# A change to a kernel

A Trainium2 kernel in raw Bass. Each change is traced through the code before it is run; then its result is given, and at the end why.

## The inputs

The reference program's inputs, by name, type and shape:

~~~text
x: float32 [16, 128, 128]
ctx_1024: float32 [16, 77, 128]
g_xattn: float32 [1]
g_ffn: float32 [1]
L0_xattn_Wq_c: float32 [128, 128]
L0_xattn_bq_c: float32 [128]
L0_xattn_Wk_s: float32 [128, 128]
L0_xattn_bk_s: float32 [128]
L0_xattn_Wv_s: float32 [128, 128]
L0_xattn_bv_s: float32 [128]
L0_xattn_Wq_s: float32 [128, 128]
L0_xattn_bq_s: float32 [128]
L0_xattn_Wk_c: float32 [128, 128]
L0_xattn_bk_c: float32 [128]
L0_xattn_Wv_c: float32 [128, 128]
L0_xattn_bv_c: float32 [128]
L0_xattn_Wg: float32 [128, 256]
L0_xattn_bg: float32 [128]
L0_ffn_gate_w: float32 [8, 128]
L0_ffn_gate_b: float32 [8]
L0_ffn_w0: float32 [8, 256, 128]
L0_ffn_b0: float32 [8, 256]
L0_ffn_w1: float32 [8, 256, 128]
L0_ffn_b1: float32 [8, 256]
L0_ffn_w2: float32 [8, 128, 256]
L0_ffn_b2: float32 [8, 128]
~~~

## The kernel

This version passes the check below.

~~~python
from contextlib import ExitStack
import concourse.bass as bass
from concourse import mybir
F32 = mybir.dt.float32
F32R = mybir.dt.float32r
BF16 = mybir.dt.bfloat16
I32 = mybir.dt.int32
ALU = mybir.AluOpType
ACT = mybir.ActivationFunctionType
AX = mybir.AxisListType.X
B = 16
L = 128
D = 128
S = 77
E = 8
H = 256
G = 2
NG = B // G
NQ = NG // 2
T = B * L
SCALE = 1.0 / float(D) ** 0.5
EPS = 1e-5
FAR = 1.0e30
LIST = T + L
NBLK = 2 * T // L + E - 1
NX = 8
FIRST = NX + 1
LOOPS = (NBLK - 2 - FIRST) // NX
IDLE = E - 1
ROW = D + 4
XS_ROWS = E * LIST + IDLE * L
Y_ROWS = 2 * T + (E + IDLE) * L
W_NAMES = ["Wq_c", "Wk_s", "Wq_s", "Wk_c", "Wv_s", "Wv_c", "WvT_s", "WvT_c", "WgT_1", "WgT_2"]
V_NAMES = ["bq_c", "bk_s", "bq_s", "bk_c", "bv_s", "bv_c", "bg", "g_x", "g_f"]
N_PACK = len(W_NAMES) * D + len(V_NAMES) + 2 * E
C_ID, C_IT, C_LT, C_UT, C_REV, C_BASE, C_JS, C_LIST = 0, 128, 256, 384, 392, 400, 408, 408 + NBLK
N_CONST = C_LIST + E
def flamingo_kernel(nc, x, ctx_in, wpack, w01, w2, b0, b1, b2, consts, dests, pads, out):
    xs = nc.dram_tensor("xs_lists", (XS_ROWS, ROW), F32).ap()
    ys = nc.dram_tensor("y_rows", (Y_ROWS, D), F32).ap()
    stack = ExitStack()
    with stack:
        def sb(name, shape, dt=F32):
            return stack.enter_context(nc.sbuf_tensor(name, shape, dt))
        def sem(name):
            return stack.enter_context(nc.semaphore(name))
        x_res = sb("x_res", [128, B, D])
        c_in = sb("c_in", [S, B, D])
        pack = sb("pack", [128, N_PACK])
        cst = sb("cst", [128, N_CONST])
        dest = sb("dest", [128, 2, B], I32)
        pad = sb("pad", [128, E + IDLE, ROW])
        pad_i = sb("pad_i", [128, E + IDLE])
        W = {n: pack[:, i * D:(i + 1) * D] for i, n in enumerate(W_NAMES)}
        V = {n: pack[:, len(W_NAMES) * D + i:len(W_NAMES) * D + i + 1] for i, n in enumerate(V_NAMES)}
        o = len(W_NAMES) * D + len(V_NAMES)
        gate_wT, gate_bB = pack[:, o:o + E], pack[:, o + E:o + 2 * E]
        ident = cst[:, C_ID:C_ID + 128]
        interpT = cst[0:S, C_IT:C_IT + L]
        A1T = sb("A1T", [128, D])
        A2T = sb("A2T", [128, D])
        U1 = sb("U1", [128, D])
        AG1T = sb("AG1T", [128, D])
        AG2T = sb("AG2T", [128, D])
        bq_rep = sb("bq_rep", [128, 2, D])
        vec = sb("vec", [128, 8])
        g1b, g2b, u2, k1s, k2s, bth, tgx, tgf = (vec[:, i:i + 1] for i in range(8))
        lt16 = sb("lt16", [128, 128], BF16)
        one16 = sb("one16", [128, 128], BF16)
        ones = sb("ones", [128, 8])
        stat = sb("stat", [128, 2, 2, G, 6])
        mv = sb("mv", [128, 2, 2, G, 2])
        var = sb("var", [128, 2, 2, G])
        rstd = sb("rstd", [128, 2, 2, G])
        halfn = sb("halfn", [128, G])
        xln = sb("xln", [128, B, D])
        tT = sb("tT", [128, 2, G * L + G * S])
        Gs = sb("Gs", [128, 2, 2, G * S])
        sr = sb("sr", [128, 2, 2 * G])
        mx = sb("mx", [128, 2, 2 * G])
        tot = sb("tot", [128, 2, 2 * G])
        nb = sb("nb", [128, 2, 2 * G])
        rs = sb("rs", [128, 2, 2 * G])
        rcp = sb("rcp", [128, 2, 2 * G])
        P1 = sb("P1", [128, 2, G, 128])
        P2 = sb("P2", [S, 2, G, 128])
        PT = sb("PT", [128, 2, 2, G, 128])
        TT = sb("TT", [128, 2, 2, G * L])
        s2c = sb("s2c", [128, 2, G * L])
        th = sb("th", [128, 2, G * L])
        dif = sb("dif", [128, 2, G * L])
        gd = sb("gd", [128, 2, G * L])
        mix = sb("mix", [128, 2, G * L])
        rows = sb("rows", [128, B, 2, ROW])
        x3T = sb("x3T", [128, 2, G * L])
        Q = 2 * G
        lg = sb("lg", [128, Q, E])
        lg2 = sb("lg2", [128, Q, E])
        m1 = sb("m1", [128, B])
        m2 = sb("m2", [128, B])
        eq = sb("eq", [128, Q, E])
        key = sb("key", [128, Q, E])
        km = sb("km", [128, Q])
        oh = sb("oh", [128, 2, Q, E])
        ohs = sb("ohs", [128, Q, E], BF16)
        ohq = sb("ohq", [128, E])
        acc = sb("acc", [128, NQ + 1, E], BF16)
        rk = sb("rk", [128, Q, E])
        prod = sb("prod", [128, 2, Q, E])
        pos = sb("pos", [128, NQ, 2, Q], I32)
        nrow = sb("nrow", [1, E])
        nrow_i = sb("nrow_i", [1, E], I32)
        nbk_i = sb("nbk_i", [E, 1], I32)
        nbk = sb("nbk", [E, 1])
        bcum = sb("bcum", [E, 1])
        cmp = sb("cmp", [E, NBLK])
        es = sb("es", [1, 2, NBLK])
        e_i = sb("e_i", [1, NBLK], I32)
        off = sb("off", [1, NBLK])
        r_i = sb("r_i", [1, NBLK], I32)
        wd = sb("wd", [128, 4, B])
        w01_f = sb("w01_f", [128, E, 2 * H])
        w01_h = sb("w01_h", [128, E, 2 * H], F32R)
        w01_l = sb("w01_l", [128, E, 2 * H], F32R)
        w2_f = sb("w2_f", [128, E, 2, D])
        b0_B = sb("b0_B", [128, E, H])
        b2_B = sb("b2_B", [128, E, D])
        b1_p = sb("b1_p", [128, E * H // 128])
        b1_r = sb("b1_r", [128, 2, E * H // 128])
        b1_3 = sb("b1_3", [128, 3, E * H // 128], BF16)
        b1_s = sb("b1_s", [3, E, H], BF16)
        xb = sb("xb", [128, NX, ROW])
        xh = sb("xh", [128, 2, 128], F32R)
        xl = sb("xl", [128, 2, 128], F32R)
        sl = sb("sl", [128, 2, H])
        hb = sb("hb", [128, 2, H])
        ab = sb("ab", [128, 2, H])
        aT = sb("aT", [128, 2, H])
        yb = sb("yb", [128, NX, D])
        yin = sb("yin", [128, NQ, 2, Q, D])
        o1 = sb("o1", [128, NQ, Q, D])
        bank = [stack.enter_context(nc.psum_tensor(f"bank{i}", [128, 512], F32)) for i in range(8)]
        s_pack, s_cst, s_dest, s_pad, s_w2, s_b0, s_b1, s_b2 = (
            sem("in_" + n) for n in "pack cst dest pad w2 b0 b1 b2".split())
        s_w01 = [sem(f"in_w01_{h}") for h in range(2)]
        s_x = [sem(f"in_x{q}") for q in range(NQ)]
        s_c = [sem(f"in_c{h}") for h in range(2)]
        s_setup = sem("setup_memsets")
        s_fold = sem("fold_products")
        s_folded = sem("folded_weights")
        s_var1, s_rstd1, s_xln = sem("var1"), sem("rstd1"), sem("xln")
        s_tp, s_tT, s_g, s_gs, s_sc = sem("xc_transposed"), sem("xc_T_in_sbuf"), sem("G_made"), sem("G_in_sbuf"), sem("scores")
        s_nb, s_exp, s_prob = sem("neg_max"), sem("exps"), sem("probs")
        s_pt, s_ptc, s_t, s_tt = sem("probs_T"), sem("probs_T_in_sbuf"), sem("t_products"), sem("t_in_sbuf")
        s_mixp, s_gate, s_mix, s_mT, s_x2 = sem("mix_products"), sem("gate_tanh"), sem("mix"), sem("mix_T"), sem("x2")
        s_var2, s_rstd2, s_rows = sem("var2"), sem("rstd2"), sem("rows_ready")
        s_x3p, s_x3T, s_lg = sem("x3_transposed"), sem("x3T_in_sbuf"), sem("logits")
        s_lgr = sem("logits_read")
        s_oh, s_rank, s_rkr, s_pos = sem("one_hots"), sem("ranks"), sem("ranks_read"), sem("positions")
        s_scat = sem("scattered")
        s_cnt, s_nrow, s_padw = sem("counts"), sem("counts_in_sbuf"), sem("pads_written")
        s_tab = sem("table_products")
        s_tabv = sem("table_steps")
        s_table = sem("tables_ready")
        s_wsp = sem("w01_hi")
        s_wsl = sem("w01_lo")
        s_b1s = sem("b1_split")
        s_b1r = sem("b1_rows")
        s_x0 = sem("in_x_first_group")
        s_padm = sem("pads_made")
        s_padz = sem("pads_zero")
        s_xb = [sem(f"block_in{b}") for b in range(NX)]
        s_sc2 = [sem(f"block_out{b}") for b in range(NX)]
        s_f1, s_f2, s_f3, s_f4, s_f5, s_f6 = (sem(n) for n in "blk_xT blk_hi blk_lo blk_h blk_silu blk_act".split())
        s_f6a = sem("blk_h0")
        s_f7, s_f8, s_f9, s_f10 = (sem(n) for n in "blk_aT blk_aT_in_sbuf blk_y blk_y_in_sbuf".split())
        s_seen = sem("block_seen")
        s_yin = [sem(f"y_in{q}") for q in range(NQ)]
        s_o1 = sem("first_choice_added")
        s_fin = sem("final_rows")
        s_out = sem("stored")
        s_wts = sem("choice_weights")
        s_v = sem("vector_step")
        s_a = sem("scalar_step")
        block = stack.enter_context(nc.Block())
        xv = x.rearrange("b l d -> l b d")
        cv = ctx_in.rearrange("b l d -> l b d")
        ov = out.rearrange("b l d -> l b d")
        yv = ys[0:2 * T, :].rearrange("(k b l) d -> l k b d", k=2, b=B)
        @block.sync
        def _(sp):
            x0 = x_res[:, 0:Q, :]
            sp.dma_start(x0[:, 0:G, :], xv[:, 0:G, :]).then_inc(s_x0, 16)
            sp.dma_start(pack[:, :], wpack).then_inc(s_pack, 16)
            sp.dma_start(c_in[:, 0:Q, :], cv[:, 0:Q, :]).then_inc(s_c[0], 16)
            sp.dma_start(x0[:, G:Q, :], xv[:, G:Q, :]).then_inc(s_x[0], 16)
            sp.dma_start(x_res[:, Q:2 * Q, :], xv[:, Q:2 * Q, :]).then_inc(s_x[1], 16)
            sp.dma_start(c_in[:, Q:B, :], cv[:, Q:B, :]).then_inc(s_c[1], 16)
            for q in range(2, NQ):
                sp.dma_start(x_res[:, q * Q:q * Q + Q, :], xv[:, q * Q:q * Q + Q, :]).then_inc(s_x[q], 16)
            sp.dma_start(w01_f[:, 0:E // 2, :], w01[:, 0:E // 2, :]).then_inc(s_w01[0], 16)
            sp.dma_start(w01_f[:, E // 2:E, :], w01[:, E // 2:E, :]).then_inc(s_w01[1], 16)
            sp.dma_start(w2_f[:, :, :, :], w2).then_inc(s_w2, 16)
            sp.dma_start(b0_B[:, :, :], b0.partition_broadcast(128)).then_inc(s_b0, 16)
            sp.dma_start(b2_B[:, :, :], b2.partition_broadcast(128)).then_inc(s_b2, 16)
            sp.wait_ge(s_b1s, 1)
            for n in range(3):
                sp.dma_start(b1_s[n:n + 1, :, :], b1_3[:, n, :]).then_inc(s_b1r, 16)
            sp.wait_ge(s_padm, 1)
            sp.dma_start(xs[E * LIST:XS_ROWS, :].rearrange("(i p) d -> p i d", p=L),
                         pad[:, E:E + IDLE, :]).then_inc(s_padw, 16)
            sp.wait_ge(s_nrow, 1)
            for e in range(E):
                n = sp.value_load(nrow_i[0:1, e:e + 1], min_val=0, max_val=T)
                sp.dma_start(xs[bass.ds(n + e * LIST, L), :], pad[:, e, :]).then_inc(s_padw, 16)
            sp.wait_ge(s_table, 1)
            sp.wait_ge(s_padw, 16 * (E + 1))
            sp.wait_ge(s_scat, 16 * 2 * B)
            def load_block(j, b):
                r = sp.value_load(r_i[0:1, bass.ds(j, 1)], min_val=0, max_val=XS_ROWS - L)
                sp.dma_start(xb[:, b, :], xs[bass.ds(r, L), :]).then_inc(s_xb[b], 16)
            for j in range(NX):
                load_block(j, j)
            with sp.Fori(0, NBLK // NX - 1) as i:
                for b in range(NX):
                    sp.wait_ge(s_sc2[b], 16 * (i + 1))
                    load_block(i * NX + (b + NX), b)
            for j in range(NBLK // NX * NX, NBLK):
                sp.wait_ge(s_sc2[j % NX], 16 * (j // NX))
                load_block(j, j % NX)
            for b in range(NX):
                sp.wait_ge(s_sc2[b], 16 * len(range(b, NBLK, NX)))
            for q in range(NQ):
                for k in range(2):
                    sp.dma_start(yin[:, q, k, :, :], yv[:, k, q * Q:q * Q + Q, :]).then_inc(s_yin[q], 16)
            for q in range(NQ):
                sp.wait_ge(s_fin, q + 1)
                sp.dma_start(ov[:, q * Q:q * Q + Q, :], x_res[:, q * Q:q * Q + Q, :]).then_inc(s_out, 16)
            sp.wait_ge(s_out, 16 * NQ)
        @block.gpsimd
        def _(pool):
            pool.memset(halfn[:, :], -0.5).then_inc(s_setup, 1)
            pool.memset(one16[:, :], 1.0).then_inc(s_setup, 1)
            pool.memset(ones[:, :], 1.0).then_inc(s_setup, 1)
            pool.memset(P1[:, :, :, S:128], 0.0).then_inc(s_setup, 1)
            pool.memset(acc[:, 0, :], 0.0).then_inc(s_setup, 1)
            pool.memset(sr[:, :, :], 0.0).then_inc(s_setup, 1)
            pool.memset(mx[:, :, :], 0.0).then_inc(s_setup, 1)
            pool.memset(rs[:, :, :], 1.0).then_inc(s_setup, 1)
            pool.wait_ge(s_setup, 8)
            def power(n, g, have, done):
                pool.wait_ge(have, g + 1)
                pool.tensor_tensor(rstd[:, n, g % 2, :], var[:, n, g % 2, :], halfn[:, :],
                                   ALU.pow).then_inc(done, 1)
            power(0, 0, s_var1, s_rstd1)
            pool.memset(pad[:, :, :], 0.0).then_inc(s_padz, 1)
            pool.wait_ge(s_pad, 16)
            pool.wait_ge(s_padz, 1)
            pool.tensor_copy(pad[:, :, D:D + 1].rearrange("p i a -> p (i a)"), pad_i[:, :]).then_inc(s_padm, 1)
            for i in range(NG + 3):
                g = i - 3
                if g >= 0:
                    power(1, g, s_var2, s_rstd2)
                if i + 1 < NG:
                    power(0, i + 1, s_var1, s_rstd1)
                if g >= 0:
                    if g % 2:
                        q = g // 2
                        pool.wait_ge(s_pos, q + 1)
                        pool.wait_ge(s_rows, g + 1)
                        for j in range(Q):
                            for k in range(2):
                                pool.indirect_dma_start(
                                    xs, bass.IndirectOffsetOnAxis(ap=pos[:, q, k, j:j + 1], axis=0),
                                    rows[:, q * Q + j, k, :], None).then_inc(s_scat, 16)
            def scatter(j, b):
                pool.wait_ge(s_f10, j + 1)
                pool.sem_inc(s_seen, 1)
                pool.indirect_dma_start(
                    ys, bass.IndirectOffsetOnAxis(ap=xb[:, b, D:D + 1].bitcast(I32), axis=0),
                    yb[:, b, :], None).then_inc(s_sc2[b], 16)
            with pool.Fori(0, NBLK // NX) as i:
                for b in range(NX):
                    scatter(i * NX + b, b)
            for j in range(NBLK // NX * NX, NBLK):
                scatter(j, j % NX)
        @block.scalar
        def _(act):
            act.dma_start(cst[:, :], consts).then_inc(s_cst, 16)
            act.dma_start(b1_p[:, :], b1).then_inc(s_b1, 16)
            act.dma_start(dest[:, :, :], dests).then_inc(s_dest, 16)
            act.dma_start(pad_i[:, :], pads).then_inc(s_pad, 16)
            act.wait_ge(s_cst, 16)
            act.activation(lt16[:, :], cst[:, C_LT:C_LT + 128], ACT.Copy).then_inc(s_folded, 1)
            act.wait_ge(s_pack, 16)
            act.activation(tgx, V["g_x"], ACT.Tanh).then_inc(s_folded, 1)
            act.activation(tgf, V["g_f"], ACT.Tanh).then_inc(s_folded, 1)
            act.wait_ge(s_fold, 1)
            for i, dst in enumerate((A1T, A2T, U1)):
                act.activation(dst[:, :], bank[0][:, i * D:i * D + D], ACT.Copy).then_inc(s_folded, 1)
            act.wait_ge(s_fold, 2)
            for i, dst in enumerate((AG1T, AG2T)):
                act.activation(dst[:, :], bank[1][:, i * D:i * D + D], ACT.Copy).then_inc(s_folded, 1)
            act.wait_ge(s_fold, 3)
            for i, (dst, sc) in enumerate(((g1b, 1.0), (g2b, 1.0), (u2, 1.0), (k1s, SCALE), (k2s, SCALE), (bth, 0.5))):
                ins = act.activation(dst, bank[2][:, i:i + 1], ACT.Copy, scale=sc)
                ins.then_inc(s_folded, 1)
            act.wait_ge(s_folded, 14)
            act.wait_ge(s_setup, 8)
            for p in range(2):
                for j in range(G):
                    act.activation(sr[:, p, j:j + 1], k1s, ACT.Copy).then_inc(s_folded, 1)
            def A2(g):
                act.wait_ge(s_tp, g + 1)
                if g >= 2:
                    act.wait_ge(s_sc, g - 1)
                act.activation(tT[:, g % 2, :], bank[0][:, 0:G * L + G * S], ACT.Copy).then_inc(s_tT, 1)
            def A4(g):
                p = g % 2
                act.wait_ge(s_g, g + 1)
                if g >= 2:
                    act.wait_ge(s_sc, g - 1)
                    act.wait_ge(s_nb, g - 1)
                act.activation(Gs[:, p, 0, :], bank[1][:, 0:G * S], ACT.Identity, bias=g1b).then_inc(s_gs, 1)
                act.activation(Gs[:, p, 1, :], bank[1][:, G * S:2 * G * S], ACT.Identity, bias=g2b).then_inc(s_gs, 1)
                act.activation(sr[0:S, p, G:2 * G], bank[1][0:S, 2 * G * S:2 * G * S + G], ACT.Identity,
                               bias=k2s[0:S, :], scale=SCALE).then_inc(s_gs, 1)
            def B2(g):
                p = g % 2
                act.wait_ge(s_nb, g + 1)
                if g >= 2:
                    act.wait_ge(s_pt, g - 1)
                for j in range(G):
                    act.activation(P1[:, p, j, 0:S], bank[2][:, j * S:j * S + S], ACT.Exp, bias=nb[:, p, j:j + 1],
                                   scale=SCALE, accum_out=rs[:, p, j:j + 1])
                for j in range(G):
                    ins = act.activation(P2[:, p, j, :], bank[2][0:S, 256 + j * L:256 + j * L + L], ACT.Exp,
                                         bias=nb[0:S, p, G + j:G + j + 1], scale=SCALE,
                                         accum_out=rs[0:S, p, G + j:G + j + 1])
                ins.then_inc(s_exp, 1)
            def B5(g):
                act.wait_ge(s_pt, g + 1)
                if g >= 2:
                    act.wait_ge(s_t, g - 1)
                act.activation(PT[:, g % 2, :, :, :].rearrange("p a b c -> p (a b c)"), bank[3][:, :],
                               ACT.Copy).then_inc(s_ptc, 1)
            def C2(g):
                p = g % 2
                act.wait_ge(s_mixp, g + 1)
                if g >= 2:
                    act.wait_ge(s_mix, g - 1)
                act.activation(s2c[:, p, :], bank[5][:, 256:512], ACT.Identity, bias=V["bv_c"])
                act.activation(th[:, p, :], bank[6][:, 0:256], ACT.Tanh, bias=bth, scale=0.5).then_inc(s_gate, 1)
            def D5(g):
                act.wait_ge(s_x3p, g + 1)
                if g >= 2:
                    act.wait_ge(s_lg, g - 1)
                act.activation(x3T[:, g % 2, :], bank[7][:, 0:256], ACT.Copy).then_inc(s_x3T, 1)
            for i in range(NG + 3):
                if i < NG:
                    A2(i)
                if 0 <= i - 2 < NG:
                    C2(i - 2)
                if i < NG:
                    A4(i)
                if 0 <= i - 1 < NG:
                    B5(i - 1)
                if 0 <= i - 3 < NG:
                    D5(i - 3)
                if i < NG:
                    B2(i)
                if i < NG:
                    if i == 0:
                        act.wait_ge(s_w01[0], 16)
                    if i == E // 2:
                        act.wait_ge(s_w01[1], 16)
                    act.activation(w01_h[:, i, :], w01_f[:, i, :], ACT.Copy).then_inc(s_wsp, 1)
            act.wait_ge(s_wts, 1)
            act.activation(wd[:, 1, :], wd[:, 0, :], ACT.Exp).then_inc(s_wts, 1)
            act.preload_act_table(ACT.Silu)
            def F2(j, p):
                act.wait_ge(s_f1, j + 1)
                act.activation(xh[:, p, :], bank[0 + p][:, 0:128], ACT.Copy).then_inc(s_f2, 1)
            def F5(j, p):
                act.wait_ge(s_f4, j + 1)
                act.activation(sl[:, p, :], bank[2 + p][:, H:2 * H], ACT.Silu).then_inc(s_f5, 1)
            def F8(j, p):
                act.wait_ge(s_f7, j + 1)
                act.activation(aT[:, p, :], bank[4 + p][:, 0:H], ACT.Copy).then_inc(s_f8, 1)
            def slot(k, u):
                if not isinstance(k, int) or 0 <= k - 1:
                    F8(k - 1, (u - 1) % 2)
                if not isinstance(k, int) or k + 3 < NBLK:
                    F2(k + 3, (u + 3) % 2)
                if not isinstance(k, int) or 0 <= k + 1 < NBLK:
                    F5(k + 1, (u + 1) % 2)
            for k in range(-3, FIRST):
                slot(k, k)
            with act.Fori(0, LOOPS) as i:
                for u in range(NX):
                    slot(i * NX + (u + FIRST), u + FIRST)
            for k in range(FIRST + LOOPS * NX, NBLK + 1):
                slot(k, k)
        @block.vector
        def _(dve):
            steps = [0]
            def link(ins):
                steps[0] += 1
                ins.then_inc(s_v, 1)
                dve.wait_ge(s_v, steps[0])
            def norm_stats(n, g, done):
                p = g % 2
                for j in range(G):
                    ins = dve.bn_stats(stat[:, n, p, j, :], x_res[:, G * g + j, :])
                link(ins)
                for j in range(G):
                    ins = dve.bn_aggr(mv[:, n, p, j, :], stat[:, n, p, j, :])
                link(ins)
                dve.tensor_scalar(var[:, n, p, :], mv[:, n, p, :, 1], EPS, None, ALU.add).then_inc(done, 1)
            def L1(g):
                dve.wait_ge(s_x0 if g == 0 else s_x[g // 2], 16)
                norm_stats(0, g, s_var1)
            def L2(g):
                p = g % 2
                dve.wait_ge(s_rstd1, g + 1)
                for j in range(G):
                    ins = dve.tensor_scalar(xln[:, G * g + j, :], x_res[:, G * g + j, :], mv[:, 0, p, j, 0:1],
                                            rstd[:, 0, p, j:j + 1], ALU.subtract, ALU.mult)
                ins.then_inc(s_xln, 1)
            def B1(g):
                p = g % 2
                dve.wait_ge(s_sc, g + 1)
                dve.wait_ge(s_gs, 3 * (g + 1))
                dve.tensor_reduce(mx[:, p, 0:G], bank[2][:, 0:G * S].rearrange("p (g s) -> p g s", g=G), AX, ALU.max)
                link(dve.tensor_reduce(mx[0:S, p, G:2 * G], bank[2][0:S, 256:512].rearrange("p (g s) -> p g s", g=G),
                                       AX, ALU.max))
                link(dve.scalar_tensor_tensor(tot[:, p, :], mx[:, p, :], SCALE, sr[:, p, :], ALU.mult, ALU.add))
                dve.tensor_tensor(nb[:, p, :], sr[:, p, :], tot[:, p, :], ALU.subtract).then_inc(s_nb, 1)
            def B3(g):
                p = g % 2
                dve.wait_ge(s_exp, g + 1)
                link(dve.reciprocal(rcp[:, p, :], rs[:, p, :]))
                for j in range(G):
                    dve.tensor_scalar(P1[:, p, j, 0:S], P1[:, p, j, 0:S], rcp[:, p, j:j + 1], None, ALU.mult)
                for j in range(G):
                    ins = dve.tensor_scalar(P2[:, p, j, :], P2[:, p, j, :], rcp[0:S, p, G + j:G + j + 1], None, ALU.mult)
                ins.then_inc(s_prob, 1)
            def B7(g):
                dve.wait_ge(s_t, g + 1)
                if g >= 2:
                    dve.wait_ge(s_mixp, g - 1)
                dve.tensor_copy(TT[:, g % 2, :, :].rearrange("p a b -> p (a b)"), bank[4][:, :]).then_inc(s_tt, 1)
            def C3(g):
                p = g % 2
                dve.wait_ge(s_gate, g + 1)
                if g >= 2:
                    dve.wait_ge(s_mT, g - 1)
                link(dve.scalar_tensor_tensor(dif[:, p, :], bank[5][:, 0:256], V["bv_s"], s2c[:, p, :],
                                              ALU.add, ALU.subtract))
                link(dve.scalar_tensor_tensor(gd[:, p, :], th[:, p, :], 1.0, dif[:, p, :], ALU.add, ALU.mult))
                dve.scalar_tensor_tensor(mix[:, p, :], gd[:, p, :], 0.5, s2c[:, p, :],
                                         ALU.mult, ALU.add).then_inc(s_mix, 1)
            def C5(g):
                dve.wait_ge(s_mT, g + 1)
                xg = x_res[:, G * g:G * g + G, :].rearrange("p b d -> p (b d)")
                dve.scalar_tensor_tensor(xg, bank[6][:, 256:512], tgx, xg, ALU.mult, ALU.add).then_inc(s_x2, 1)
            def D1(g):
                dve.wait_ge(s_x2, g + 1)
                norm_stats(1, g, s_var2)
            def D3(g):
                p = g % 2
                dve.wait_ge(s_rstd2, g + 1)
                for j in range(G):
                    ins = dve.tensor_scalar(rows[:, G * g + j, 0, 0:D], x_res[:, G * g + j, :], mv[:, 1, p, j, 0:1],
                                            rstd[:, 1, p, j:j + 1], ALU.subtract, ALU.mult)
                link(ins)
                dve.tensor_copy(rows[:, G * g:G * g + G, 1, 0:D], rows[:, G * g:G * g + G, 0, 0:D]).then_inc(s_rows, 1)
            def choose(k, src, m_out):
                link(dve.tensor_reduce(m_out, src, AX, ALU.max))
                link(dve.tensor_tensor(eq[:, :, :], src, m_out.rearrange("p (q a) -> p q a", a=1).to_broadcast([128, Q, E]), ALU.is_equal))
                rev = cst[:, C_REV:C_REV + E].rearrange("p (a e) -> p a e", a=1).to_broadcast([128, Q, E])
                link(dve.tensor_tensor(key[:, :, :], eq[:, :, :], rev, ALU.mult))
                link(dve.tensor_reduce(km[:, :], key[:, :, :], AX, ALU.max))
                link(dve.tensor_tensor(oh[:, k, :, :], key[:, :, :],
                                       km[:, :].rearrange("p (q a) -> p q a", a=1).to_broadcast([128, Q, E]), ALU.is_equal))
            def R1(q):
                dve.wait_ge(s_lg, 2 * q + 2)
                gb = gate_bB.rearrange("p (a e) -> p a e", a=1).to_broadcast([128, Q, E])
                ins = dve.tensor_tensor(lg[:, :, :], bank[7][:, 256:256 + Q * E].rearrange("p (q e) -> p q e", q=Q), gb, ALU.add)
                link(ins)
                choose(0, lg[:, :, :], m1[:, q * Q:q * Q + Q])
                link(dve.scalar_tensor_tensor(lg2[:, :, :], oh[:, 0, :, :], -FAR, lg[:, :, :], ALU.mult, ALU.add))
                choose(1, lg2[:, :, :], m2[:, q * Q:q * Q + Q])
                dve.tensor_tensor(ohs[:, :, :], oh[:, 0, :, :], oh[:, 1, :, :], ALU.add).then_inc(s_oh, 1)
                dve.wait_ge(s_oh, q + 1)
                link(dve.tensor_reduce(ohq[:, :], ohs[:, :, :].rearrange("p q e -> p e q"), AX, ALU.add))
                link(dve.tensor_tensor(acc[:, q + 1, :], acc[:, q, :], ohq[:, :], ALU.add))
            def R3(q):
                dve.wait_ge(s_rank, q + 1)
                base = cst[:, C_BASE:C_BASE + E].rearrange("p (a e) -> p a e", a=1).to_broadcast([128, Q, E])
                link(dve.tensor_tensor(rk[:, :, :], bank[7][:, 320:320 + Q * E].rearrange("p (q e) -> p q e", q=Q), base, ALU.add))
                for k in range(2):
                    ins = dve.tensor_tensor(prod[:, k, :, :], oh[:, k, :, :], rk[:, :, :], ALU.mult)
                link(ins)
                with nc.allow_low_precision(reason="whole numbers below 2**24, summed in float32"):
                    dve.tensor_reduce(pos[:, q, :, :], prod[:, :, :, :], AX, ALU.add).then_inc(s_pos, 1)
            dve.wait_ge(s_pack, 16)
            for i, n in enumerate(("bq_c", "bq_s")):
                ins = dve.tensor_copy(bq_rep[:, i, :], V[n].to_broadcast([128, D]))
            link(ins)
            L1(0)
            L2(0)
            dve.wait_ge(s_dest, 16)
            for k in range(2):
                dve.tensor_copy(rows[:, :, k, D:D + 1].bitcast(I32).rearrange("p b a -> p (b a)"), dest[:, k, :])
                dve.memset(rows[:, :, k, D + 1:ROW], 0.0)
            dve.wait_ge(s_folded, 18)
            dve.wait_ge(s_setup, 8)
            for i in range(NG + 3):
                if 0 <= i - 1 < NG:
                    B3(i - 1)
                if 0 <= i - 3 < NG:
                    D1(i - 3)
                if 0 <= i - 2 < NG:
                    C3(i - 2)
                if 0 <= i - 3 < NG:
                    D3(i - 3)
                if 0 <= i - 1 < NG:
                    B7(i - 1)
                if 0 <= i - 2 < NG:
                    C5(i - 2)
                if i + 1 < NG:
                    L1(i + 1)
                if i < NG:
                    B1(i)
                if i + 1 < NG:
                    L2(i + 1)
                if 0 <= i - 3 < NG and i % 2 == 0:
                    R1((i - 3) // 2)
                    R3((i - 3) // 2)
                if i < NG:
                    dve.wait_ge(s_wsp, i + 1)
                    dve.tensor_tensor(w01_l[:, i, :], w01_f[:, i, :], w01_h[:, i, :].bitcast(F32),
                                      ALU.subtract).then_inc(s_wsl, 1)
                if i == 0:
                    dve.wait_ge(s_b1, 16)
                    link(dve.tensor_copy(b1_3[:, 0, :], b1_p[:, :]))
                    link(dve.tensor_tensor(b1_r[:, 0, :], b1_p[:, :], b1_3[:, 0, :], ALU.subtract))
                    link(dve.tensor_copy(b1_3[:, 1, :], b1_r[:, 0, :]))
                    link(dve.tensor_tensor(b1_r[:, 1, :], b1_r[:, 0, :], b1_3[:, 1, :], ALU.subtract))
                    dve.tensor_copy(b1_3[:, 2, :], b1_r[:, 1, :]).then_inc(s_b1s, 1)
            link(dve.tensor_tensor(wd[:, 0, :], m2[:, :], m1[:, :], ALU.subtract))
            dve.sem_inc(s_wts, 1)
            dve.wait_ge(s_cnt, 1)
            dve.tensor_copy(nrow_i[:, :], bank[3][0:1, 8:8 + E]).then_inc(s_nrow, 1)
            link(dve.tensor_scalar(nbk_i[:, :], bank[3][0:E, 0:1], 1.0 / L, (L - 1.0) / L - 0.498, ALU.mult, ALU.add))
            dve.tensor_copy(nbk[:, :], nbk_i[:, :]).then_inc(s_tabv, 1)
            dve.wait_ge(s_tab, 1)
            link(dve.tensor_copy(bcum[:, :], bank[3][0:E, 1:2]))
            dve.tensor_scalar(cmp[:, :], cst[0:E, C_JS:C_JS + NBLK], bcum[:, 0:1], None, ALU.is_ge).then_inc(s_tabv, 1)
            dve.wait_ge(s_tab, 2)
            link(dve.tensor_copy(es[:, :, :].rearrange("p a j -> p (a j)"), bank[3][0:1, 16:16 + 2 * NBLK]))
            dve.tensor_scalar(e_i[:, :], es[:, 0, :], E - 1.0, None, ALU.min)
            dve.tensor_scalar(off[:, :], es[:, 0, :], float(LIST), None, ALU.mult).then_inc(s_tabv, 1)
            dve.wait_ge(s_tabv, 3)
            link(dve.scalar_tensor_tensor(off[:, :], es[:, 1, :], -float(L), off[:, :], ALU.mult, ALU.add))
            link(dve.scalar_tensor_tensor(r_i[:, :], cst[0:1, C_JS:C_JS + NBLK], float(L), off[:, :], ALU.mult, ALU.add))
            dve.sem_inc(s_table, 1)
            dve.wait_ge(s_b0, 16)
            dve.wait_ge(s_b2, 16)
            def F3(j, p):
                dve.wait_ge(s_f2, j + 1)
                dve.tensor_tensor(xl[:, p, :], bank[0 + p][:, 0:128], xh[:, p, :].bitcast(F32), ALU.subtract).then_inc(s_f3, 1)
            def F6F10(k, u):
                first = not isinstance(k, int) or k < NBLK
                second = not isinstance(k, int) or k >= 1
                p, b = u % 2, (u - 1) % NX
                if first:
                    e = dve.value_load(e_i[0:1, bass.ds(k, 1)], min_val=0, max_val=E - 1)
                    b0e = b0_B[:, bass.ds(e, 1), :].rearrange("p a h -> p (a h)")
                    dve.wait_ge(s_f5, k + 1)
                    dve.tensor_tensor(hb[:, p, :], bank[2 + p][:, 0:H], b0e, ALU.add).then_inc(s_f6a, 1)
                if second:
                    e = dve.value_load(e_i[0:1, bass.ds(k - 1, 1)], min_val=0, max_val=E - 1)
                    b2e = b2_B[:, bass.ds(e, 1), :].rearrange("p a d -> p (a d)")
                    dve.wait_ge(s_f9, k)
                    if not isinstance(k, int) or k - 1 >= NX:
                        dve.wait_ge(s_sc2[b], 16 * turns(k))
                    dve.tensor_tensor(yb[:, b, :], bank[6 + 1 - p][:, 0:D], b2e, ALU.add).then_inc(s_f10, 1)
                if first:
                    dve.wait_ge(s_f6a, k + 1)
                    dve.tensor_tensor(ab[:, p, :], hb[:, p, :], sl[:, p, :], ALU.mult).then_inc(s_f6, 1)
            def turns(k):
                return (k - 1) // NX if isinstance(k, int) else turn[0]
            turn = [None]
            def slot(k, u):
                if not isinstance(k, int) or k >= 0:
                    F6F10(k, u)
                if not isinstance(k, int) or k + 3 < NBLK:
                    F3(k + 3, (u + 3) % 2)
            for k in range(-3, FIRST):
                slot(k, k)
            with dve.Fori(0, LOOPS) as i:
                turn[0] = i + 1
                for u in range(NX):
                    slot(i * NX + (u + FIRST), u + FIRST)
            for k in range(FIRST + LOOPS * NX, NBLK + 1):
                slot(k, k)
            dve.wait_ge(s_wts, 2)
            link(dve.tensor_scalar(wd[:, 2, :], wd[:, 1, :], 1.0, None, ALU.add))
            link(dve.reciprocal(wd[:, 3, :], wd[:, 2, :]))
            link(dve.tensor_scalar(wd[:, 0, :], wd[:, 3, :], tgf, None, ALU.mult))
            link(dve.tensor_tensor(wd[:, 1, :], wd[:, 1, :], wd[:, 0, :], ALU.mult))
            for q in range(NQ):
                dve.wait_ge(s_yin[q], 32)
                for j in range(Q):
                    t = q * Q + j
                    ins = dve.scalar_tensor_tensor(o1[:, q, j, :], yin[:, q, 0, j, :], wd[:, 0, t:t + 1],
                                                   x_res[:, t, :], ALU.mult, ALU.add)
                link(ins)
                for j in range(Q):
                    t = q * Q + j
                    ins = dve.scalar_tensor_tensor(x_res[:, t, :], yin[:, q, 1, j, :], wd[:, 1, t:t + 1],
                                                   o1[:, q, j, :], ALU.mult, ALU.add)
                ins.then_inc(s_fin, 1)
        @block.tensor
        def _(pe):
            pe.wait_ge(s_pack, 16)
            pe.wait_ge(s_v, 1)
            bqr_c, bqr_s = bq_rep[:, 0, :], bq_rep[:, 1, :]
            pe.matmul(bank[0][:, 0:D], W["Wk_s"], W["Wq_c"], start=True, stop=True)
            pe.matmul(bank[0][:, D:2 * D], W["Wq_s"], W["Wk_c"], start=True, stop=True)
            pe.matmul(bank[0][:, 2 * D:3 * D], W["Wk_s"], bqr_c, start=True, stop=True).then_inc(s_fold, 1)
            pe.matmul(bank[1][:, 0:D], W["Wv_s"], W["WgT_1"], start=True, stop=True)
            pe.matmul(bank[1][:, D:2 * D], W["Wv_c"], W["WgT_2"], start=True, stop=True).then_inc(s_fold, 1)
            for i, (a, b) in enumerate(((W["Wq_c"], V["bk_s"]), (W["Wk_c"], V["bq_s"]), (W["Wq_s"], V["bk_c"]),
                                        (bqr_c, V["bk_s"]), (bqr_s, V["bk_c"]))):
                pe.matmul(bank[2][:, i:i + 1], a, b, start=True, stop=True)
            pe.wait_ge(s_cst, 16)
            pe.matmul(bank[2][:, 5:6], W["WgT_1"], V["bv_s"], start=True, stop=False)
            pe.matmul(bank[2][:, 5:6], W["WgT_2"], V["bv_c"], start=False, stop=False)
            pe.matmul(bank[2][:, 5:6], ident, V["bg"], start=False, stop=True).then_inc(s_fold, 1)
            pe.wait_ge(s_folded, 14)
            def A1(g):
                p = g % 2
                pe.wait_ge(s_c[0 if g < 2 else 1], 16)
                if g >= 1:
                    pe.wait_ge(s_tT, g)
                pe.wait_ge(s_xln, g + 1)
                for j in range(G):
                    pe.transpose(bank[0][:, G * L + j * S:G * L + j * S + S], c_in[:, G * g + j, :], cst[0:S, C_ID:C_ID + S])
                for j in range(G):
                    ins = pe.transpose(bank[0][:, j * L:j * L + L], xln[:, G * g + j, :], ident)
                ins.then_inc(s_tp, 1)
            def A3(g):
                p = g % 2
                pe.wait_ge(s_tT, g + 1)
                if g >= 1:
                    pe.wait_ge(s_gs, 3 * g)
                cT = tT[:, p, G * L:G * L + G * S]
                pe.matmul(bank[1][:, 0:G * S], A1T[:, :], cT, start=True, stop=True)
                pe.matmul(bank[1][:, G * S:2 * G * S], A2T[:, :], cT, start=True, stop=True)
                for j in range(G):
                    ins = pe.matmul(bank[1][0:S, 2 * G * S + j:2 * G * S + j + 1], cT[:, j * S:j * S + S], u2,
                                    start=True, stop=True)
                ins.then_inc(s_g, 1)
            def A5(g):
                p = g % 2
                pe.wait_ge(s_gs, 3 * (g + 1))
                if g >= 1:
                    pe.wait_ge(s_exp, g)
                cT = tT[:, p, G * L:G * L + G * S]
                pe.matmul(bank[2][:, 0:G * S], U1[:, :], cT, start=True, stop=False, skip_group_check=True)
                for j in range(G):
                    pe.matmul(bank[2][:, j * S:j * S + S], tT[:, p, j * L:j * L + L], Gs[:, p, 0, j * S:j * S + S],
                              start=False, stop=(j == G - 1), skip_group_check=True)
                for j in range(G):
                    ins = pe.matmul(bank[2][0:S, 256 + j * L:256 + j * L + L], Gs[:, p, 1, j * S:j * S + S],
                                    tT[:, p, j * L:j * L + L], start=True, stop=True)
                ins.then_inc(s_sc, 1)
            def B4(g):
                p = g % 2
                pe.wait_ge(s_prob, g + 1)
                if g >= 1:
                    pe.wait_ge(s_ptc, g)
                for j in range(G):
                    pe.transpose(bank[3][:, j * L:j * L + L], P1[:, p, j, :], ident)
                for j in range(G):
                    ins = pe.matmul(bank[3][:, 256 + j * L:256 + j * L + L], P2[:, p, j, :], interpT, start=True, stop=True)
                ins.then_inc(s_pt, 1)
            def B6(g):
                p = g % 2
                pe.wait_ge(s_ptc, g + 1)
                if g >= 1:
                    pe.wait_ge(s_tt, g)
                for j in range(G):
                    pe.matmul(bank[4][:, j * L:j * L + L], c_in[:, G * g + j, :], PT[0:S, p, 0, j, :], start=True, stop=True)
                for j in range(G):
                    ins = pe.matmul(bank[4][:, 256 + j * L:256 + j * L + L], xln[:, G * g + j, :], PT[:, p, 1, j, :],
                                    start=True, stop=True)
                ins.then_inc(s_t, 1)
            def C1(g):
                p = g % 2
                pe.wait_ge(s_tt, g + 1)
                if g >= 1:
                    pe.wait_ge(s_mix, g)
                    pe.wait_ge(s_x2, g)
                t1, t2 = TT[:, p, 0, :], TT[:, p, 1, :]
                pe.matmul(bank[5][:, 0:256], W["WvT_s"], t1, start=True, stop=True)
                pe.matmul(bank[5][:, 256:512], W["WvT_c"], t2, start=True, stop=True)
                pe.matmul(bank[6][:, 0:256], AG1T[:, :], t1, start=True, stop=False)
                pe.matmul(bank[6][:, 0:256], AG2T[:, :], t2, start=False, stop=True).then_inc(s_mixp, 1)
            def C4(g):
                p = g % 2
                pe.wait_ge(s_mix, g + 1)
                for j in range(G):
                    ins = pe.transpose(bank[6][:, 256 + j * L:256 + j * L + L], mix[:, p, j * L:j * L + L], ident)
                ins.then_inc(s_mT, 1)
            def D4(g):
                pe.wait_ge(s_rows, g + 1)
                if g >= 1:
                    pe.wait_ge(s_x3T, g)
                    if g % 2 == 0:
                        pe.wait_ge(s_pos, g // 2)
                for j in range(G):
                    ins = pe.transpose(bank[7][:, j * L:j * L + L], rows[:, G * g + j, 0, 0:D], ident)
                ins.then_inc(s_x3p, 1)
            def D6(g):
                p = g % 2
                pe.wait_ge(s_x3T, g + 1)
                for j in range(G):
                    o = 256 + (G * p + j) * E
                    ins = pe.matmul(bank[7][:, o:o + E], x3T[:, p, j * L:j * L + L], gate_wT, start=True, stop=True)
                ins.then_inc(s_lg, 1)
            def R2(q):
                pe.wait_ge(s_oh, q + 1)
                R = bank[7][:, 320:320 + Q * E].rearrange("p (q e) -> p q e", q=Q)
                pe.matmul(R, one16[:, :], acc[:, q, :].rearrange("p (a e) -> p a e", a=1).to_broadcast([128, Q, E]),
                          start=True, stop=False, skip_group_check=True)
                for j in range(Q - 1):
                    pe.matmul(R[:, j + 1:Q, :], one16[:, :],
                              ohs[:, j, :].rearrange("p (a e) -> p a e", a=1).to_broadcast([128, Q - 1 - j, E]),
                              start=False, stop=False, skip_group_check=True)
                pe.matmul(R, lt16[:, :], ohs[:, :, :], start=False, stop=True, skip_group_check=True).then_inc(s_rank, 1)
            for i in range(NG + 3):
                if i < NG:
                    A1(i)
                if 0 <= i - 2 < NG:
                    C1(i - 2)
                if 0 <= i - 1 < NG:
                    B4(i - 1)
                if i < NG:
                    A3(i)
                if 0 <= i - 3 < NG:
                    D4(i - 3)
                if 0 <= i - 1 < NG:
                    B6(i - 1)
                if i < NG:
                    A5(i)
                if 0 <= i - 2 < NG:
                    C4(i - 2)
                if 0 <= i - 3 < NG:
                    D6(i - 3)
                if 0 <= i - 3 < NG and i % 2 == 0:
                    R2((i - 3) // 2)
            pe.wait_ge(s_pos, NQ)
            pe.matmul(bank[3][0:E, 0:1], acc[:, NQ, :], one16[:, 0:1], start=True, stop=True)
            pe.matmul(bank[3][0:1, 8:8 + E], one16[:, 0:1], acc[:, NQ, :], start=True, stop=True).then_inc(s_cnt, 1)
            pe.wait_ge(s_tabv, 1)
            pe.wait_ge(s_nrow, 1)
            pe.matmul(bank[3][0:E, 1:2], cst[0:E, C_UT:C_UT + E], nbk[:, :], start=True, stop=True).then_inc(s_tab, 1)
            pe.wait_ge(s_tabv, 2)
            pe.matmul(bank[3][0:1, 16:16 + NBLK], ones[0:E, 0:1], cmp[:, :], start=True, stop=True)
            pe.matmul(bank[3][0:1, 16 + NBLK:16 + 2 * NBLK], nbk[:, :], cmp[:, :], start=True, stop=True).then_inc(s_tab, 1)
            pe.wait_ge(s_wsl, E)
            pe.wait_ge(s_w2, 16)
            pe.wait_ge(s_b1r, 48)
            pe.wait_ge(s_table, 1)
            def F1(j, p, b, n):
                pe.wait_ge(s_xb[b], n)
                pe.transpose(bank[0 + p][:, 0:128], xb[:, b, 0:D], ident).then_inc(s_f1, 1)
            def F4(j, p):
                e = pe.value_load(e_i[0:1, bass.ds(j, 1)], min_val=0, max_val=E - 1)
                pe.wait_ge(s_f3, j + 1)
                wh = w01_h[:, bass.ds(e, 1), :].rearrange("p a n -> p (a n)")
                wl = w01_l[:, bass.ds(e, 1), :].rearrange("p a n -> p (a n)")
                pe.matmul(bank[2 + p][:, :], xh[:, p, :], wh, start=True, stop=False, skip_group_check=True)
                pe.matmul(bank[2 + p][:, :], xh[:, p, :], wl, start=False, stop=False, skip_group_check=True)
                pe.matmul(bank[2 + p][:, :], xl[:, p, :], wh, start=False, stop=False, skip_group_check=True)
                b1e = b1_s[0:3, bass.ds(e, 1), :].rearrange("p a n -> p (a n)")
                pe.matmul(bank[2 + p][:, H:2 * H], one16[0:3, :], b1e, start=False, stop=True,
                          skip_group_check=True).then_inc(s_f4, 1)
            def F7(j, p):
                pe.wait_ge(s_f6, j + 1)
                for h in range(2):
                    ins = pe.transpose(bank[4 + p][:, h * 128:h * 128 + 128], ab[:, p, h * 128:h * 128 + 128], ident)
                ins.then_inc(s_f7, 1)
            def F9(j, p):
                e = pe.value_load(e_i[0:1, bass.ds(j, 1)], min_val=0, max_val=E - 1)
                pe.wait_ge(s_f8, j + 1)
                for h in range(2):
                    ins = pe.matmul(bank[6 + p][:, 0:D], aT[:, p, h * 128:h * 128 + 128],
                                    w2_f[:, bass.ds(e, 1), h, :].rearrange("p a n -> p (a n)"),
                                    start=(h == 0), stop=(h == 1))
                ins.then_inc(s_f9, 1)
            def slot(k, u):
                if not isinstance(k, int) or 0 <= k + 1 < NBLK:
                    F4(k + 1, (u + 1) % 2)
                if not isinstance(k, int) or k >= 1:
                    F9(k - 1, (u - 1) % 2)
                if not isinstance(k, int) or k + 3 < NBLK:
                    n = 16 * ((k + 3) // NX + 1) if isinstance(k, int) else 16 * (turn[0] + (u + 3) // NX)
                    F1(k + 3, (u + 3) % 2, (u + 3) % NX, n)
                if not isinstance(k, int) or 0 <= k < NBLK:
                    F7(k, u % 2)
            turn = [None]
            for k in range(-3, FIRST):
                slot(k, k)
            with pe.Fori(0, LOOPS) as i:
                turn[0] = i + 1
                for u in range(NX):
                    slot(i * NX + (u + FIRST), u + FIRST)
            for k in range(FIRST + LOOPS * NX, NBLK + 1):
                slot(k, k)
def kernel(**inputs):
    import numpy as np
    import concourse.bacc as bacc
    from concourse.bass_utils import run_bass_kernel_spmd
    a = {k: np.asarray(v) for k, v in inputs.items()}
    f = np.float32
    def xa(n):
        return a["L0_xattn_" + n]
    def col(v):
        return np.broadcast_to(v.reshape(-1, 1), (128, 1))
    wgT = xa("Wg").T
    wpack = np.concatenate(
        [xa("Wq_c"), xa("Wk_s"), xa("Wq_s"), xa("Wk_c"), xa("Wv_s"), xa("Wv_c"), xa("Wv_s").T, xa("Wv_c").T,
         wgT[0:D], wgT[D:2 * D]]
        + [col(xa(n)) for n in ("bq_c", "bk_s", "bq_s", "bk_c", "bv_s", "bv_c", "bg")]
        + [col(a["g_xattn"]), col(a["g_ffn"]), a["L0_ffn_gate_w"].T,
           np.broadcast_to(a["L0_ffn_gate_b"].reshape(1, E), (128, E))], axis=1)
    w01 = np.concatenate([a["L0_ffn_w0"].transpose(2, 0, 1), a["L0_ffn_w1"].transpose(2, 0, 1)], axis=2)
    w2 = a["L0_ffn_w2"].reshape(E, D, 2, 128).transpose(3, 0, 2, 1)
    b1 = a["L0_ffn_b1"].reshape(128, E * H // 128)
    consts = np.zeros((128, N_CONST), f)
    consts[:, C_ID:C_ID + 128] = np.eye(128)
    at = np.clip((np.arange(L, dtype=f) + f(0.5)) * f(S / L) - f(0.5), f(0), f(S - 1))
    lo = np.floor(at).astype(np.int32)
    w = at - lo.astype(f)
    for i in range(L):
        consts[lo[i], C_IT + i] += f(1) - w[i]
        consts[min(lo[i] + 1, S - 1), C_IT + i] += w[i]
    consts[:, C_LT:C_LT + 128] = np.triu(np.ones((128, 128)), 1)
    consts[0:E, C_UT:C_UT + E] = np.triu(np.ones((E, E)))
    consts[:, C_REV:C_REV + E] = E - np.arange(E)
    consts[:, C_BASE:C_BASE + E] = np.arange(E) * LIST
    consts[:, C_JS:C_JS + NBLK] = np.arange(NBLK)
    tok = np.arange(B)[None, :] * L + np.arange(128)[:, None]
    dests = np.stack([tok, T + tok], axis=1).astype(np.int32)
    pads = (2 * T + np.arange(E + IDLE)[None, :] * L + np.arange(128)[:, None]).astype(np.int32).view(f)
    feeds = {"x": a["x"], "ctx_in": a["ctx_1024"], "wpack": wpack, "w01": w01, "w2": w2, "b0": a["L0_ffn_b0"],
             "b1": b1, "b2": a["L0_ffn_b2"], "consts": consts, "dests": dests, "pads": pads}
    nc = bacc.Bacc("TRN2", target_bir_lowering=False, num_devices=1)
    arrays, args = {}, []
    for name, v in feeds.items():
        v = np.ascontiguousarray(v)
        arrays[f"in_{name}"] = v
        args.append(nc.dram_tensor(f"in_{name}", v.shape, mybir.dt.from_np(v.dtype), kind="ExternalInput").ap())
    out = nc.dram_tensor("out", (B, L, D), F32, kind="ExternalOutput").ap()
    flamingo_kernel(nc, *args, out)
    r = run_bass_kernel_spmd(nc, [arrays], core_ids=[0])
    return r.results[0]["out"]
~~~

## The check

Each version is built for the chip and then run in the instruction-level simulator with its race detector on. The run must end, and the outputs must be finite and agree with the reference within bounds. A version can fail by a data race, a semaphore race, a deadlock, NaN or inf, wrong values, a read of memory that it has not written, or a refusal by the build. The simulator fills memory that was never written with NaN and refuses most reads of bytes that still belong to an earlier tile.

## Change 1, to the kernel above

~~~diff
--- before.py
+++ after.py
@@ -24,7 +24,7 @@
 LIST = T + L
 NBLK = 2 * T // L + E - 1
 NX = 8
-FIRST = NX + 1
+FIRST = NX + 2
 LOOPS = (NBLK - 2 - FIRST) // NX
 IDLE = E - 1
 ROW = D + 4
@@ -388,7 +388,7 @@
                 act.wait_ge(s_f7, j + 1)
                 act.activation(aT[:, p, :], bank[4 + p][:, 0:H], ACT.Copy).then_inc(s_f8, 1)
             def slot(k, u):
-                if not isinstance(k, int) or 0 <= k - 1:
+                if not isinstance(k, int) or 1 <= k <= NBLK:
                     F8(k - 1, (u - 1) % 2)
                 if not isinstance(k, int) or k + 3 < NBLK:
                     F2(k + 3, (u + 3) % 2)
@@ -399,7 +399,7 @@
             with act.Fori(0, LOOPS) as i:
                 for u in range(NX):
                     slot(i * NX + (u + FIRST), u + FIRST)
-            for k in range(FIRST + LOOPS * NX, NBLK + 1):
+            for k in range(FIRST + LOOPS * NX, NBLK + 2):
                 slot(k, k)
         @block.vector
         def _(dve):
@@ -571,40 +571,34 @@
             def F3(j, p):
                 dve.wait_ge(s_f2, j + 1)
                 dve.tensor_tensor(xl[:, p, :], bank[0 + p][:, 0:128], xh[:, p, :].bitcast(F32), ALU.subtract).then_inc(s_f3, 1)
-            def F6F10(k, u):
-                first = not isinstance(k, int) or k < NBLK
-                second = not isinstance(k, int) or k >= 1
-                p, b = u % 2, (u - 1) % NX
-                if first:
+            turn = [None]
+            def slot(k, u):
+                loop = not isinstance(k, int)
+                p, b = u % 2, (u - 2) % NX
+                if loop or 0 <= k < NBLK:
                     e = dve.value_load(e_i[0:1, bass.ds(k, 1)], min_val=0, max_val=E - 1)
                     b0e = b0_B[:, bass.ds(e, 1), :].rearrange("p a h -> p (a h)")
                     dve.wait_ge(s_f5, k + 1)
                     dve.tensor_tensor(hb[:, p, :], bank[2 + p][:, 0:H], b0e, ALU.add).then_inc(s_f6a, 1)
-                if second:
-                    e = dve.value_load(e_i[0:1, bass.ds(k - 1, 1)], min_val=0, max_val=E - 1)
+                if loop or k >= 2:
+                    e = dve.value_load(e_i[0:1, bass.ds(k - 2, 1)], min_val=0, max_val=E - 1)
                     b2e = b2_B[:, bass.ds(e, 1), :].rearrange("p a d -> p (a d)")
-                    dve.wait_ge(s_f9, k)
-                    if not isinstance(k, int) or k - 1 >= NX:
-                        dve.wait_ge(s_sc2[b], 16 * turns(k))
-                    dve.tensor_tensor(yb[:, b, :], bank[6 + 1 - p][:, 0:D], b2e, ALU.add).then_inc(s_f10, 1)
-                if first:
+                    dve.wait_ge(s_f9, k - 1)
+                    if loop or k - 2 >= NX:
+                        dve.wait_ge(s_sc2[b], 16 * (turn[0] + (u - 2) // NX if loop else (k - 2) // NX))
+                    dve.tensor_tensor(yb[:, b, :], bank[6 + p][:, 0:D], b2e, ALU.add).then_inc(s_f10, 1)
+                if loop or 0 <= k < NBLK:
                     dve.wait_ge(s_f6a, k + 1)
                     dve.tensor_tensor(ab[:, p, :], hb[:, p, :], sl[:, p, :], ALU.mult).then_inc(s_f6, 1)
-            def turns(k):
-                return (k - 1) // NX if isinstance(k, int) else turn[0]
-            turn = [None]
-            def slot(k, u):
-                if not isinstance(k, int) or k >= 0:
-                    F6F10(k, u)
-                if not isinstance(k, int) or k + 3 < NBLK:
-                    F3(k + 3, (u + 3) % 2)
+                if loop or 0 <= k + 2 < NBLK:
+                    F3(k + 2, p)
             for k in range(-3, FIRST):
                 slot(k, k)
             with dve.Fori(0, LOOPS) as i:
                 turn[0] = i + 1
                 for u in range(NX):
                     slot(i * NX + (u + FIRST), u + FIRST)
-            for k in range(FIRST + LOOPS * NX, NBLK + 1):
+            for k in range(FIRST + LOOPS * NX, NBLK + 2):
                 slot(k, k)
             dve.wait_ge(s_wts, 2)
             link(dve.tensor_scalar(wd[:, 2, :], wd[:, 1, :], 1.0, None, ALU.add))
@@ -806,7 +800,7 @@
             def slot(k, u):
                 if not isinstance(k, int) or 0 <= k + 1 < NBLK:
                     F4(k + 1, (u + 1) % 2)
-                if not isinstance(k, int) or k >= 1:
+                if not isinstance(k, int) or 1 <= k <= NBLK:
                     F9(k - 1, (u - 1) % 2)
                 if not isinstance(k, int) or k + 3 < NBLK:
                     n = 16 * ((k + 3) // NX + 1) if isinstance(k, int) else 16 * (turn[0] + (u + 3) // NX)
@@ -820,7 +814,7 @@
                 turn[0] = i + 1
                 for u in range(NX):
                     slot(i * NX + (u + FIRST), u + FIRST)
-            for k in range(FIRST + LOOPS * NX, NBLK + 1):
+            for k in range(FIRST + LOOPS * NX, NBLK + 2):
                 slot(k, k)
 def kernel(**inputs):
     import numpy as np
~~~

### Trace

1. Hunks in order.
 - `FIRST = NX + 2` moves FIRST from 9 to 10. It feeds LOOPS and the peeled/loop split of the scalar, vector and tensor block pipelines.
 - Scalar `slot`: the guard of F8 becomes `1 <= k <= NBLK`.
 - Scalar tail: `NBLK + 2` adds one slot.
 - Vector `slot` is rewritten: F6F10 is inlined. The output add moves from block k-1 to block k-2, touching `yb[:, b]`, `bank[6 + p]`, `s_f9`, `s_sc2[b]` and `s_f10`. F3 moves from k+3 to k+2, touching `xl`, banks 0/1, `s_f2` and `s_f3`. `turns(k)` disappears.
 - Vector tail: one more slot.
 - Tensor `slot`: F9 gets the guard `1 <= k <= NBLK`, and its tail also gains one slot.

2. Trip counts. NBLK = 2·2048/128 + 7 = 39. Old LOOPS = (39-2-9)//8 = 3; new LOOPS = (39-2-10)//8 = 27//8 = 3. The peeled head is k = -3..9, the loop covers k = 10..33, and the tail `range(34, 41)` is k = 34..40. The largest index in the loop is F1(36), F2(36) and F3(35), all below 39. The calls pass u = 10..17 with k = 8i + u, so parity and k mod 8 agree with u.

3. Scalar hunks. Does every F8 run once? F8(k-1) runs for k = 1..39, that is blocks 0..38. At k = 40 the F8 guard is false, F2 needs 43 < 39, and F5 needs 41 < 39, so the slot is empty. F5's and F2's other guards are as before; F2(0) comes at k = -3. Thirty-nine of each: closed.

4. Tensor hunks. F9(k-1) runs for k = 1..39, blocks 0..38; k = 40 is empty (F4, F1 and F7 guards all false). For F1 in the loop, `16 * (turn[0] + (u + 3) // NX)` with turn = i+1: at k = 10, u = 10 it is 16·(1+1) = 32 on `s_xb[5]`, and block 13 is the second load of slot 5, so 32 is right. At u = 13, block 16: 16·(1+2) = 48 on slot 0, the third load. Correct.

5. F3 at k+2. It runs from k = -2 (block 0) to k = 36 (block 38). `F3(k + 2, p)` has p = u % 2, the parity of k+2. Is it in time for F4? Tensor slot k runs F4(k+1), waiting `s_f3 >= k+2`; F3(k+1) is in vector slot k-1, before vector slot k waits on anything that follows F4(k+1). For example, tensor slot 0's F4(1) needs F3(1) from vector slot -1. No cycle arises there.
 Could xl or xh be overwritten early? F3(j) waits `s_f2 >= j+1`; F2(j) waits for F1(j), which the tensor queue issues after F4(j-2) (F4(k+1) then F1(k+3) in one slot). The Trainium skill's tensor page says matmuls start and complete in program order, so F4(j-2) has finished reading xh[p] and xl[p]. F4(j-2) itself waited for F3(j-2), so bank p is free too for F1(j).

6. The output add. Banks: j = k-2 has parity p, F9(j) writes `bank[6 + j % 2]`, and the add reads `bank[6 + p]`. Right bank. Can F9(j) overwrite bank 6+p before the add of block j-2 has read it? That add stands in vector slot j, ahead of the `ab` multiply that increments `s_f6`. F9(j) follows F8(j), F7(j) and that `s_f6 >= j+1`. The vector queue is strict FIFO, by the skill's PSUM page, and the next op starts only after the pipe empties, by its vector page (absent a held case it may start earlier, but the multiply also ends after the add read its inputs). The order stands for this purpose.
 The wait `s_f9 >= k-1` asks for blocks 0..k-2, made in tensor slot k-1. That slot needs F3(k) from vector slot k-2 and F8(k-2), which rests on F6(k-2). All precede vector slot k: no cycle.

7. The `hb`, `sl`, `ab` reuse. F5(k+1) writes sl[p'] after F4(k+1), which is queued behind F7(k-1), which waited `s_f6 >= k`. The multiply of block k-1 has therefore read sl. `ab[p]` at k is written after `s_f5 >= k+1`, after F4(k), queued behind F7(k-2). Both hold.

8. The `s_sc2` wait in the vector slot, by number:
 `dve.wait_ge(s_sc2[b], 16 * (turn[0] + (u - 2) // NX if loop else (k - 2) // NX))`.
 Python parses the argument as (turn[0] + (u-2)//NX) if loop, else (k-2)//NX. The purpose: before refilling yb[b] with block k-2, the (k-2)//8 earlier blocks of that slot must have been scattered. Peeled head: k = 9 is block 7, under NX, no wait. Tail: k = 34 is block 32, b = 0, 16·4 = 64; blocks 0, 8, 16, 24 give 64. Right.
 Loop: `turn[0] = i + 1`. At i = 0, u = 10: (10-2)//8 = 1, so the bound is 16·(1+1) = 32 on `s_sc2[0]`. The block is 8 and only block 0 has gone before it, giving 16. The removed form used `turn[0]` alone, i+1, which equals (k-1)//8 there; here (u-2)//8 is 1 for all of u = 10..17, so the bound is i+2, one turn too many.

9. Can anything else raise `s_sc2[0]` to 32? Its only increments are in `scatter(j, b)`, 16 per block, with b = j mod 8. The second one is block 8's, which starts with `pool.wait_ge(s_f10, j + 1)`, that is s_f10 >= 9. `s_f10` is incremented only by the output add, once per block. At vector slot 10 the adds of blocks 0..7 are done, so s_f10 = 8. The ninth is the add directly behind the wait. Vector waits for gpsimd's scatter of block 8, and gpsimd waits for vector's add of block 8. The other queues then stop: tensor F7(10) lacks `s_f6 >= 11`, and sync waits `s_sc2[0] >= 32` before loading block 16 (its i = 1 trip) as well. No release exists.

10. Anything met earlier? Vector slots -3..9 use constants that steps 3–7 found consistent. The loads of blocks 8..15 need `s_sc2[b] >= 16` from blocks 0..7, which do come. `xb[b]` index words are read by the scatter before that. The added slots use legal operands already in use; no new buffer appears.

11. Weighing: the bound of 32 at the first loop trip is met on every schedule and depends on its own successor. No race or wrong value comes before it. The forecast is a hang with the vector queue stopped at `s_sc2[0] >= 32` for block 8.

Verdict before the run: it deadlocks (chance of passing: 2 in 100).

### Result

The version deadlocked.

~~~text
DeadlockException: Deadlock detected!
simulate(): machine quiescent with 10 timeline(s) still parked — deadlock:
  Core 0: DVE waits for PL, PL waits for DVE.
  The program has branches, so an instruction said to be still to come may never run.
  Core 0: DVE is stuck at I-4877 (FusedRegOps, just before kernel.py:589): block_out0 (Sem172) is 16 and must be >= 32. PL I-788 (DMACopy, kernel.py:279) adds 16 on each pass of its loop, and PL is stuck in that loop at I-785; 1 more instruction would add to it.
  Core 0: PL is stuck at I-785 (EventSemaphore, just before kernel.py:279): blk_y_in_sbuf (Sem190) is 8 and must be >= 9. DVE I-2301 (TensorTensor, kernel.py:589) would add 1, but comes 1 instruction after I-4877, where DVE is stuck; 14 more instructions would add to it.
  Core 0: PE is stuck at I-4018 (Matmult, kernel.py:790): blk_act (Sem185) is 10 and must be >= 11. DVE I-2309 (TensorTensor, kernel.py:592) would add 1, but comes 2 instructions after I-4877, where DVE is stuck; 12 more instructions would add to it.
  Core 0: ACT is stuck at I-1193 (Activation, kernel.py:389): blk_aT (Sem187) is 10 and must be >= 11. PE I-4019 (Matmult, kernel.py:790) would add 1, but comes 1 instruction after I-4018, where PE is stuck; 12 more instructions would add to it.
  Core 0: SP is
~~~

## Trying a fix

Step 8 found this fault, and step 9 its closed ring: the message has `block_out0` at 16 against 32, and `blk_y_in_sbuf` at 8 against 9. The loop's bound must be `turn[0]` alone, since `(u - 2) // NX` adds one turn throughout u = 10..17.

~~~diff
--- before.py
+++ after.py
@@ -586,5 +586,5 @@
                     dve.wait_ge(s_f9, k - 1)
                     if loop or k - 2 >= NX:
-                        dve.wait_ge(s_sc2[b], 16 * (turn[0] + (u - 2) // NX if loop else (k - 2) // NX))
+                        dve.wait_ge(s_sc2[b], 16 * (turn[0] if loop else (k - 2) // NX))
                     dve.tensor_tensor(yb[:, b, :], bank[6 + p][:, 0:D], b2e, ALU.add).then_inc(s_f10, 1)
                 if loop or 0 <= k < NBLK:
~~~

In the loop, k - 2 = 8i + u - 2 gives i + 1 earlier blocks per slot, which is `turn[0]`; the tail asks 64 from k = 34 on, again met. Each wait now rests on the add eight slots back. The remaining risk is a race that the hang hid in the delayed add or F3, but the orders through `s_f6` and the tensor queue cover `bank[6 + p]` and `xl`, and the `s_sc2[b]` wait covers `yb`. Chance of passing: 93 in 100.

The patched version passed the check.

The pass confirms that the scatter ring is gone and that no fault hidden by it shows in the simulator; the patched version was not run on a chip. The patch cures the fault: the bound is exact on all three loop trips, and the wait still guards each refill of `yb[:, b]` in the loop. No part of the change is given up, and the tensor queue's similar `turn[0] + (u + 3) // NX` is already right.

## Why change 1 failed

The rule that decides the case comes from the code: a refill of `yb[:, b]` may wait only for scatters of earlier blocks of that slot, never for one that needs the refill itself. Before the change the bare `turn[0]` was that exact count, because FIRST = NX + 1 lined up with the add of block k-1. FIRST = NX + 2 keeps it exact for block k-2. A chip would hang as well (not run): the Trainium skill's page on hangs names unsatisfiable semaphore waits as a cause.

The trace in hindsight. The verdict before the run was right, and by the real cause: steps 8 and 9 decided it.

Step 1 is loose in one count: "Vector tail: one more slot", said likewise of the scalar and tensor tails. The bound `NBLK + 2` does add the slot k = 40, but `FIRST` also moves the start of the tail. The old tail is k = 33..39 and the new one k = 34..40, seven slots each; the part that grows is the peeled head, -3..9 instead of -3..8. Step 2's ranges are right, and the verdict does not rest on the slip.

The message bears out step 10 in that nothing was reported before block 8. The pass of the patched version bears out, in the simulator, the bank, `xl` and `ab` reuse closed in steps 5 to 7.

To carry over. When the bound of a wait in a software-pipelined loop is rewritten, or the slot at which the loop starts moves, evaluate the bound on the first loop trip and compare it with the increments that can arrive without the waiting instruction or anything queued behind it.
